# Starting credits and wait thresholds of the handshake semaphores in the front phase and the scan phase

A Trainium2 kernel in raw Bass, reviewed for correctness before it was run.

## The reference

~~~python
import numpy as np
import jax
import jax.numpy as jnp
def _softmax(x, axis=-1):
    return jax.nn.softmax(x, axis=axis)
def _gelu(x):
    return jax.nn.gelu(x, approximate=True)
def _silu(x):
    return jax.nn.silu(x)
def _sigmoid(x):
    return jax.nn.sigmoid(x)
def _layernorm(x, axis=-1, eps=1e-05):
    m = jnp.mean(x, axis=axis, keepdims=True)
    v = jnp.var(x, axis=axis, keepdims=True)
    return (x - m) / jnp.sqrt(v + eps)
def _scatter_add(tgt, idx, src, axis=0):
    return tgt.at[idx].add(src)
def _segment_sum(src, seg, n):
    return jax.ops.segment_sum(src, seg, n)
kernel_name = 'mk_flamingo_gated_d1_seqx_r4_45ef9e'
def setup_inputs(seed: int=0):
    np.random.seed(seed)
    _w = jnp.asarray
    def _rec_inputs():
        import jax
        import jax.numpy as jnp
        _rk = jax.random.key(seed)
        x = 2.818e-05 + 1 * jax.random.normal(jax.random.fold_in(_rk, 1), (4, 512, 512), jnp.float32)
        _lenS = 512 - jax.random.randint(jax.random.fold_in(_rk, 7), (4,), 0, max(1, 512 // 4) + 1, jnp.int32)
        _lenS2 = 512 - jax.random.randint(jax.random.fold_in(_rk, 8), (4,), 0, max(1, 512 // 4) + 1, jnp.int32)
        _ctx_1024P = jax.random.normal(jax.random.fold_in(_rk, 11), (4, 16, 256), jnp.float32)
        _ctx_1024c = jax.random.dirichlet(jax.random.fold_in(_rk, 511), 0.3 * jnp.ones((16,), jnp.float32), (4, 512))
        _ctx_1024t = jnp.einsum('bsk,bkd->bsd', _ctx_1024c, _ctx_1024P)
        _ctx_1024t = _ctx_1024t * jax.lax.rsqrt(jnp.mean(jnp.square(_ctx_1024t)) + 1e-12) * 0.953939
        ctx_1024 = 7.22013e-05 + 1.00017 * (_ctx_1024t + 0.3 * jax.random.normal(jax.random.fold_in(_rk, 611), (4, 512, 256), jnp.float32))
        _g = jax.random.normal(jax.random.fold_in(_rk, 9001), (2, 1), jnp.float32)
        _g = jnp.sign(_g) * jnp.maximum(jnp.abs(_g), 1.0) + (_g == 0) * 1.0
        g_xattn = _g[0]
        g_ffn = _g[1]
        return (x, ctx_1024, g_xattn, g_ffn)
    x, ctx_1024, g_xattn, g_ffn = _rec_inputs()
    def _L0_xattn_setup():
        import jax, jax.numpy as jnp
        import numpy as np
        B_, L_, D_MODEL = (4, 512, 256)
        D_STATE, D_CONV, EXPAND = (16, 4, 2)
        D_INNER = EXPAND * D_MODEL
        DT_RANK = (D_MODEL + 15) // 16
        def silu(x):
            return x * jax.nn.sigmoid(x)
        key = jax.random.key(seed)
        ks = jax.random.split(key, 10)
        f32 = jnp.float32
        hidden_states = jax.random.normal(ks[0], (B_, L_, D_MODEL), dtype=f32)
        z = jax.random.normal(ks[1], (B_, D_INNER, L_), dtype=f32)
        in_proj_w = jax.random.normal(ks[2], (D_INNER, D_MODEL), dtype=f32) * 0.02
        conv_w = jax.random.normal(ks[3], (D_INNER, 1, D_CONV), dtype=f32) * 0.1
        conv_b = jax.random.normal(ks[4], (D_INNER,), dtype=f32) * 0.02
        x_proj_w = jax.random.normal(ks[5], (DT_RANK + 2 * D_STATE, D_INNER), dtype=f32) * 0.02
        dt_proj_w = jax.random.uniform(ks[6], (D_INNER, DT_RANK), dtype=f32, minval=-DT_RANK ** (-0.5), maxval=DT_RANK ** (-0.5))
        dt = jnp.exp(jax.random.uniform(ks[7], (D_INNER,), dtype=f32, minval=np.log(0.001), maxval=np.log(0.1)))
        dt_proj_b = jnp.log(jnp.expm1(dt))
        A_log = jnp.log(jnp.broadcast_to(jnp.arange(1, D_STATE + 1, dtype=f32), (D_INNER, D_STATE)))
        D = jnp.ones((D_INNER,), f32)
        return {'hidden_states': hidden_states, 'z': z, 'in_proj_w': in_proj_w, 'conv_w': conv_w, 'conv_b': conv_b, 'x_proj_w': x_proj_w, 'dt_proj_w': dt_proj_w, 'dt_proj_b': dt_proj_b, 'A_log': A_log, 'D': D}
    _L0_xattn_all = _L0_xattn_setup()
    _L0_xattn_in = {k: v for k, v in _L0_xattn_all.items() if k in ('in_proj_w', 'conv_w', 'conv_b', 'x_proj_w', 'dt_proj_w', 'dt_proj_b', 'A_log', 'D')}
    del _L0_xattn_all
    def _L0_ffn_setup():
        import jax, jax.numpy as jnp
        import numpy as np
        N_EMBD = 512
        D_FF = 4 * N_EMBD
        BATCH, SEQ = (4, 512)
        EPS = 1e-05
        def rmsnorm(x):
            return x * jax.lax.rsqrt(jnp.mean(x * x, axis=-1, keepdims=True) + 1e-06)
        def activation_quant(x):
            scale = 127.0 / jnp.clip(jnp.max(jnp.abs(x), axis=-1, keepdims=True), EPS, None)
            return jnp.clip(jnp.round(x * scale), -128, 127) / scale
        def weight_quant(w):
            scale = 1.0 / jnp.clip(jnp.mean(jnp.abs(w)), EPS, None)
            return jnp.clip(jnp.round(w * scale), -1, 1) / scale
        def bitlinear(x, w):
            xn = rmsnorm(x)
            xq = xn + jax.lax.stop_gradient(activation_quant(xn) - xn)
            wq = w + jax.lax.stop_gradient(weight_quant(w) - w)
            return jnp.einsum('bsi,oi->bso', xq, wq)
        key = jax.random.key(seed)
        k0, k1, k2, k3 = jax.random.split(key, 4)
        x = jax.random.normal(k0, (BATCH, SEQ, N_EMBD), dtype=jnp.float32)
        s_in = 1.0 / np.sqrt(N_EMBD)
        s_ff = 1.0 / np.sqrt(D_FF)
        w1 = jax.random.normal(k1, (D_FF, N_EMBD), dtype=jnp.float32) * s_in
        w2 = jax.random.normal(k2, (D_FF, N_EMBD), dtype=jnp.float32) * s_in
        w3 = jax.random.normal(k3, (N_EMBD, D_FF), dtype=jnp.float32) * s_ff
        return {'x': x, 'w1': w1, 'w2': w2, 'w3': w3}
    _L0_ffn_all = _L0_ffn_setup()
    _L0_ffn_in = {k: v for k, v in _L0_ffn_all.items() if k in ('w1', 'w2', 'w3')}
    del _L0_ffn_all
    return {'x': x, 'ctx_1024': ctx_1024, 'g_xattn': g_xattn, 'g_ffn': g_ffn, 'L0_xattn_in_proj_w': _L0_xattn_in['in_proj_w'], 'L0_xattn_conv_w': _L0_xattn_in['conv_w'], 'L0_xattn_conv_b': _L0_xattn_in['conv_b'], 'L0_xattn_x_proj_w': _L0_xattn_in['x_proj_w'], 'L0_xattn_dt_proj_w': _L0_xattn_in['dt_proj_w'], 'L0_xattn_dt_proj_b': _L0_xattn_in['dt_proj_b'], 'L0_xattn_A_log': _L0_xattn_in['A_log'], 'L0_xattn_D': _L0_xattn_in['D'], 'L0_ffn_w1': _L0_ffn_in['w1'], 'L0_ffn_w2': _L0_ffn_in['w2'], 'L0_ffn_w3': _L0_ffn_in['w3']}
def reference(x, ctx_1024, g_xattn, g_ffn, L0_xattn_in_proj_w, L0_xattn_conv_w, L0_xattn_conv_b, L0_xattn_x_proj_w, L0_xattn_dt_proj_w, L0_xattn_dt_proj_b, L0_xattn_A_log, L0_xattn_D, L0_ffn_w1, L0_ffn_w2, L0_ffn_w3):
    import jax
    import jax.numpy as jnp
    def _L0_xattn_ref(hidden_states, z, in_proj_w, conv_w, conv_b, x_proj_w, dt_proj_w, dt_proj_b, A_log, D):
        import jax, jax.numpy as jnp
        import numpy as np
        B_, L_, D_MODEL = (4, 512, 256)
        D_STATE, D_CONV, EXPAND = (16, 4, 2)
        D_INNER = EXPAND * D_MODEL
        DT_RANK = (D_MODEL + 15) // 16
        def silu(x):
            return x * jax.nn.sigmoid(x)
        Bsz, L, _ = hidden_states.shape
        d_inner, _, d_conv = conv_w.shape
        dt_rank = dt_proj_w.shape[1]
        d_state = A_log.shape[1]
        x = jnp.einsum('bld,ed->bel', hidden_states, in_proj_w)
        xc = jax.lax.conv_general_dilated(x, conv_w, window_strides=(1,), padding=[(d_conv - 1, 0)], feature_group_count=d_inner, dimension_numbers=('NCH', 'OIH', 'NCH'))
        x = silu(xc + conv_b[None, :, None])
        x_dbl = jnp.einsum('bdl,ed->bel', x, x_proj_w)
        dt_low, Bm, Cm = jnp.split(x_dbl, [dt_rank, dt_rank + d_state], axis=1)
        dt = jnp.einsum('brl,dr->bdl', dt_low, dt_proj_w)
        dt = jax.nn.softplus(dt + dt_proj_b[None, :, None])
        A = -jnp.exp(A_log)
        dt_t = jnp.moveaxis(dt, -1, 0)
        B_t = jnp.moveaxis(Bm, -1, 0)
        C_t = jnp.moveaxis(Cm, -1, 0)
        u_t = jnp.moveaxis(x, -1, 0)
        def step(state, inp):
            d, b, c, u = inp
            dA = jnp.exp(d[..., None] * A)
            state = state * dA + (d * u)[..., None] * b[:, None, :]
            y = jnp.einsum('bdn,bn->bd', state, c)
            return (state, y)
        state0 = jnp.zeros((Bsz, d_inner, d_state), x.dtype)
        _, ys = jax.lax.scan(step, state0, (dt_t, B_t, C_t, u_t))
        y = jnp.moveaxis(ys, 0, 2)
        y = y + D[None, :, None] * x
        y = y * silu(z)
        return jnp.swapaxes(y, 1, 2)
    def _L0_ffn_ref(x, w1, w2, w3):
        import jax, jax.numpy as jnp
        import numpy as np
        N_EMBD = 512
        D_FF = 4 * N_EMBD
        BATCH, SEQ = (4, 512)
        EPS = 1e-05
        def rmsnorm(x):
            return x * jax.lax.rsqrt(jnp.mean(x * x, axis=-1, keepdims=True) + 1e-06)
        def activation_quant(x):
            scale = 127.0 / jnp.clip(jnp.max(jnp.abs(x), axis=-1, keepdims=True), EPS, None)
            return jnp.clip(jnp.round(x * scale), -128, 127) / scale
        def weight_quant(w):
            scale = 1.0 / jnp.clip(jnp.mean(jnp.abs(w)), EPS, None)
            return jnp.clip(jnp.round(w * scale), -1, 1) / scale
        def bitlinear(x, w):
            xn = rmsnorm(x)
            xq = xn + jax.lax.stop_gradient(activation_quant(xn) - xn)
            wq = w + jax.lax.stop_gradient(weight_quant(w) - w)
            return jnp.einsum('bsi,oi->bso', xq, wq)
        h = jax.nn.silu(bitlinear(x, w1)) * bitlinear(x, w2)
        return bitlinear(h, w3)
    x = x + jnp.tanh(g_xattn[0]) * _L0_xattn_ref(ctx_1024, _layernorm(x, axis=-1), L0_xattn_in_proj_w, L0_xattn_conv_w, L0_xattn_conv_b, L0_xattn_x_proj_w, L0_xattn_dt_proj_w, L0_xattn_dt_proj_b, L0_xattn_A_log, L0_xattn_D)
    x = x + jnp.tanh(g_ffn[0]) * _L0_ffn_ref(_layernorm(x, axis=-1), L0_ffn_w1, L0_ffn_w2, L0_ffn_w3)
    return x
_drawn_inputs = setup_inputs
def setup_inputs(seed=0):
    import zlib
    import numpy as np
    out = dict(_drawn_inputs(seed))
    spreads = {'L0_xattn_D': (1.0, 0.6)}
    factors = {'L0_xattn_conv_b': 3.946,
     'L0_xattn_x_proj_w': 8.0,
     'L0_xattn_dt_proj_w': 8.0,
     'L0_xattn_dt_proj_b': 8.0,
     'L0_xattn_A_log': 8.0}
    for name, (base, spread) in spreads.items():
        noise = np.random.default_rng([zlib.crc32(name.encode()), seed]).standard_normal(out[name].shape)
        drawn = base * np.exp(spread * noise) if base else spread * noise
        out[name] = jnp.asarray(drawn.astype(out[name].dtype))
    for name, factor in factors.items():
        out[name] = (out[name] * factor).astype(out[name].dtype)
    return out
~~~

## The kernel before

This version passed the check below.

~~~python
from contextlib import ExitStack
import concourse.bass as bass
from concourse import mybir
from concourse.alu_op_type import AluOpType as ALU
ACT = mybir.ActivationFunctionType
AX = mybir.AxisListType
F32 = mybir.dt.float32
BF16 = mybir.dt.bfloat16
U8 = mybir.dt.uint8
P = 128
NB, L, DM = 4, 512, 512
DC = 256
NS, RANK = 16, 16
NE = DM // P
KC = DC // P
FF = 2048
KF = FF // P
NCH = FF // 512
TAPS = 4
WCOLS = DM * FF // P
GN = 2
STEPS = 8
GROUPS = NS // GN
MAGIC = 12582912.0
SMALL_E = 0.015625
POOL_M1 = (1, 3, 5, 7)
class Line:
    def __init__(self, sem, book, name):
        self.sem, self.marks, self.per = sem, book.setdefault(name, {}), book.get(name + " per turn", 1)
        self.book, self.name = book, name
        self.base = self.n = 0
    def turn(self, index):
        self.base, self.n = index * self.per, 0
        return self
    def did(self, ins, mark=None):
        ins.then_inc(self.sem, 1)
        self.n += 1
        if mark is not None:
            self.marks[mark] = self.n
        self.book[self.name + " per turn"] = max(self.n, self.book.get(self.name + " per turn", 0))
    def own(self, eng):
        eng.wait_ge(self.sem, self.base + self.n)
    def need(self, eng, mark, index):
        eng.wait_ge(self.sem, index * self.per + self.marks.get(mark, 1))
def build(nc, book, x, ctx_t, in_w, xp_w, dt_w, weights, consts, out):
    u_dram = nc.dram_tensor("u_scratch", [NB, P, NE, L], F32).ap()
    bc_dram = nc.dram_tensor("bc_scratch", [NB, 2 * NS, L], F32).ap()
    with ExitStack() as ctx:
        def sb(name, shape, dt=F32):
            return ctx.enter_context(nc.sbuf_tensor(name, shape, dt))
        def sem(name):
            return ctx.enter_context(nc.semaphore(name))
        def line(name):
            return Line(sem("s_" + name), book, name)
        wq = sb("wq", [P, 3, WCOLS], BF16)
        dt_all = sb("dt_all", [P, NB, NE, L])
        du_all = sb("du_all", [P, NB, NE, L])
        arena = sb("arena", [P, 22528])
        cst = sb("cst", [P, 96])
        ident = sb("ident", [P, P])
        ident_b = sb("ident_b", [P, P], BF16)
        diag_d = sb("diag_d", [P, NE, P])
        sm = sb("sm", [P, 256])
        banks = [ctx.enter_context(nc.psum_tensor(f"bank{i}", [P, 512], F32)) for i in range(8)]
        def view(at, *shape):
            n = 1
            for m in shape:
                n *= m
            v = arena[:, at:at + n]
            if len(shape) == 2:
                v = v.rearrange("p (a b) -> p a b", a=shape[0])
            if len(shape) == 3:
                v = v.rearrange("p (a b c) -> p a b c", a=shape[0], b=shape[1])
            return v
        dA = [view(0, GN, L), view(1024, GN, L)]
        dBu = [view(2048, GN, L), view(3072, GN, L)]
        hh = [view(4096, GN, L), view(5120, GN, L)]
        bb = [view(6144, GN, L), view(7168, GN, L)]
        cc = [view(8192, GN, L), view(9216, GN, L)]
        x2 = view(10240, NE, L)
        xin = view(12288, NE, L)
        ubuf = view(14336, NE, L)
        hbuf = view(16384, NCH, 512)
        th = [view(18432, 512), view(18944, 512)]
        hq = view(19456, 1024).bitcast(BF16)
        hqT = view(20480, 1024).bitcast(BF16).rearrange("p (a b) -> p a b", a=KF)
        xq = view(21504, 256).bitcast(BF16)
        xqT = view(21760, 256).bitcast(BF16).rearrange("p (a b) -> p a b", a=NE)
        xc = view(22016, 512)
        raw = view(0, WCOLS)
        ctx_sb = view(8192, KC, L)
        ipw = view(9216, KC, DM)
        ee = view(10240, NE, L)
        ln = view(14336, NE, L)
        poly = view(16384, NE, L)
        mask = view(18432, 512).bitcast(U8).rearrange("p (a b) -> p a b", a=NE)
        xpad = [view(18944, 516), view(19460, 516)]
        acc = [view(19976, 512), view(20488, 512)]
        xd = view(21000, 512)
        dtw = view(21512, DM)
        xpw = view(22024, NE, RANK + 2 * NS)
        cw = cst[:, 0:16].rearrange("p (e k) -> p e k", e=NE)
        cb, dtb, dskip = cst[:, 16:20], cst[:, 20:24], cst[:, 24:28]
        a_neg = cst[:, 28:92].rearrange("p (e n) -> p e n", e=NE)
        gates = cst[:, 92:94]
        col = iter(range(256))
        def small(n=1):
            a = next(col)
            for _ in range(n - 1):
                next(col)
            return sm[:, a:a + n]
        one, magic, nhalf = small(), small(), small(16)
        wsum, wabs, wmean, winv = small(8), small(), small(3), small()
        bn6 = small(24).rearrange("p (a b) -> p a b", a=4)
        mv4 = small(8).rearrange("p (a b) -> p a b", a=4)
        xmv = small(32).rearrange("p (a b) -> p a b", a=16)
        rstd, zbias, rstd_h, zbias_h = small(16), small(16), small(16), small(16)
        gx_h, m1d, m2d, g3d = small(), small(), small(), small()
        st6, mv, am, v1, cfac, amx, ri, cs, sa, sbv, sah, kk, k2 = (
            small(6), small(2), small(), small(), small(), small(), small(), small(), small(), small(),
            small(), small(), small())
        amh, ssq, am1, ss1, v2, rh, amhx, csh, fin = (
            small(4), small(4), small(), small(), small(), small(), small(), small(), small(2))
        ones = diag_d[:, 0, :]
        d_cst, d_ctx, d_w, d_x = sem("d_cst"), sem("d_ctx"), sem("d_w"), sem("d_x")
        d_bw, d_uw = sem("d_bw"), sem("d_uw")
        d_b = [sem("d_b0"), sem("d_b1")]
        d_c = [sem("d_c0"), sem("d_c1")]
        d_u, d_xin, d_out = sem("d_u"), sem("d_xin"), sem("d_out")
        s_prep, s_prep_a, s_id, s_du, s_xst = (
            sem("s_prep"), sem("s_prep_a"), sem("s_id"), sem("s_du"), sem("s_xst"))
        FV, FA, FP, FG = line("front_vector"), line("front_scalar"), line("front_tensor"), line("front_pool")
        WV, WA, WP = line("weight_vector"), line("weight_scalar"), line("weight_tensor")
        s_exp, s_m1v, s_m1p, s_scan, s_m2, s_sum, s_seed = (
            sem("s_exp"), sem("s_m1v"), sem("s_m1p"), sem("s_scan"), sem("s_m2"), sem("s_sum"), sem("s_seed"))
        YV, YA, YP = line("gate_vector"), line("gate_scalar"), line("gate_tensor")
        MV, MA, MP, MG = line("mlp_vector"), line("mlp_scalar"), line("mlp_tensor"), line("mlp_pool")
        s_fin = sem("s_fin")
        s_gone = sem("s_gone")
        def plain(eng):
            eng.sem_inc(s_gone, 1)
        def front_tensor(pe, b):
            FP.turn(b)
            pe.wait_ge(d_ctx, 16 * (b + 1))
            for e in range(NE):
                if e >= 2:
                    FA.need(pe, f"ev{e - 2}", b)
                for k in range(KC):
                    mm = pe.matmul(banks[e % 2][:, :], ipw[:, k, e * P:(e + 1) * P], ctx_sb[:, k, :],
                                   start=(k == 0), stop=(k == KC - 1))
                FP.did(mm, f"in{e}")
            for e in range(NE):
                FV.need(pe, f"u{e}", b)
                mm = pe.matmul(banks[2][0:RANK + 2 * NS, :], xpw[:, e, :], du_all[:, b, e, :],
                               start=(e == 0), stop=(e == NE - 1))
            FP.did(mm, "xp")
            FA.need(pe, "xd", b)
            for e in range(NE):
                FP.did(pe.matmul(banks[3 + e][:, :], dtw[0:RANK, e * P:(e + 1) * P], xd[0:RANK, :],
                                 start=True, stop=True), f"dt{e}")
        def front_scalar_a(act, b):
            FA.turn(b)
            def evac(e):
                FP.need(act, f"in{e}", b)
                if e >= 2:
                    FV.need(act, f"u{e - 2}", b)
                act.activation(xpad[e % 2][:, 3:3 + L], banks[e % 2][:, :], ACT.Copy)
                FA.did(act.activation(acc[e % 2], banks[e % 2][:, :], ACT.Identity,
                                      bias=cb[:, e:e + 1], scale=cw[:, e, 3:4]), f"ev{e}")
            def tanh(e):
                FV.need(act, f"conv{e}", b)
                FA.did(act.activation(banks[3 + e][:, :], acc[e % 2], ACT.Tanh), f"th{e}")
            evac(0)
            evac(1)
            tanh(0)
            evac(2)
            tanh(1)
            evac(3)
            tanh(2)
            tanh(3)
            FP.need(act, "xp", b)
            act.wait_ge(d_bw, 16 * b)
            FA.did(act.activation(xd[0:RANK + 2 * NS, :], banks[2][0:RANK + 2 * NS, :], ACT.Copy), "xd")
        def front_scalar_b(act, b):
            for e in range(NE):
                FP.need(act, f"dt{e}", b)
                act.activation(ee[:, e, :], banks[3 + e][:, :], ACT.Abs, bias=dtb[:, e:e + 1])
                FA.did(act.activation(dt_all[:, b, e, :], banks[3 + e][:, :], ACT.Relu,
                                      bias=dtb[:, e:e + 1]), f"relu{e}")
            FA.own(act)
            FA.did(act.activation(ee, ee, ACT.Exp, scale=-1.0), "ee")
            FA.own(act)
            FA.did(act.activation(ln, ee, ACT.Ln, bias=one, scale=1.0), "ln")
        def front_vector_a(v, b):
            FV.turn(b)
            def conv(e):
                FA.need(v, f"ev{e}", b)
                for k in (2, 1, 0):
                    if k < 2:
                        FV.own(v)
                    FV.did(v.scalar_tensor_tensor(out=acc[e % 2], in0=xpad[e % 2][:, k:k + L],
                                                  scalar=cw[:, e, k:k + 1], in1=acc[e % 2],
                                                  op0=ALU.mult, op1=ALU.add), f"conv{e}")
            def silu(e):
                FA.need(v, f"th{e}", b)
                FV.did(v.scalar_tensor_tensor(out=du_all[:, b, e, :], in0=banks[3 + e][:, :], scalar=1.0,
                                              in1=acc[e % 2], op0=ALU.add, op1=ALU.mult), f"u{e}")
            conv(0)
            conv(1)
            silu(0)
            conv(2)
            silu(1)
            conv(3)
            silu(2)
            silu(3)
            v.wait_ge(d_x, 16 * (b + 1))
            for e in range(NE):
                FV.did(v.bn_stats(bn6[:, e, :], xin[:, e, :]))
            FV.own(v)
            plain(v)
            for e in range(NE):
                FV.did(v.bn_aggr(mv4[:, e, :], bn6[:, e, :]))
            FV.own(v)
            v.tensor_copy(xmv[:, bass.ds(4 * b, 4), :], mv4).then_inc(s_xst, 1)
        def front_vector_b(v, b):
            FA.need(v, "ee", b)
            FV.did(v.tensor_scalar(mask, ee, SMALL_E, None, ALU.is_lt))
            FA.need(v, "ln", b)
            FG.need(v, "poly", b)
            FV.own(v)
            plain(v)
            FV.did(v.copy_predicated(ln, mask, poly))
            FV.own(v)
            FV.did(v.tensor_tensor(dt_all[:, b, :, :], dt_all[:, b, :, :], ln, ALU.add), "dt")
        def front_pool(g, b):
            FG.turn(b)
            FA.need(g, "ee", b)
            plain(g)
            FG.did(g.tensor_scalar(poly, ee, 1.0 / 3.0, -0.5, ALU.mult, ALU.add))
            FG.own(g)
            FG.did(g.tensor_tensor(poly, poly, ee, ALU.mult))
            FG.own(g)
            plain(g)
            FG.did(g.tensor_scalar(poly, poly, 1.0, 1.0, ALU.mult, ALU.add))
            FG.own(g)
            FG.did(g.tensor_tensor(poly, poly, ee, ALU.mult), "poly")
            FV.need(g, "dt", b)
            g.wait_ge(d_uw, 16 * (b + 1))
            plain(g)
            g.tensor_tensor(du_all[:, b, :, :], du_all[:, b, :, :], dt_all[:, b, :, :], ALU.mult).then_inc(s_du, 1)
        WC = WCOLS // 8
        def weight_scalar_sum(act, w):
            WA.turn(w)
            act.wait_ge(d_w, 16 * (w + 1))
            for c in range(8):
                WA.did(act.activation(wq[:, w, c * WC:(c + 1) * WC], raw[:, c * WC:(c + 1) * WC], ACT.Abs,
                                      accum_out=wsum[:, c:c + 1]), "sum")
        def weight_tensor(pe, w):
            WP.turn(w)
            WA.need(pe, "sum", w)
            WP.did(pe.matmul(banks[7][:, 0:8], ones, wsum, start=True, stop=True), "total")
        def weight_vector_mean(v, w):
            WV.turn(w)
            WP.need(v, "total", w)
            WV.did(v.reduce_sum(wabs, banks[7][:, 0:8], AX.X))
            WV.own(v)
            WV.did(v.tensor_scalar(wabs, wabs, 1.0 / (DM * FF), 1e-5, ALU.mult, ALU.max))
            WV.own(v)
            WV.did(v.tensor_copy(wmean[:, bass.ds(w, 1)], wabs))
            WV.did(v.reciprocal(winv, wabs), "inv")
        def weight_scalar_round(act, w):
            WV.need(act, "inv", w)
            for c in range(4):
                s = slice(c * 2 * WC, (c + 1) * 2 * WC)
                WA.did(act.activation(raw[:, s], raw[:, s], ACT.Identity, bias=magic, scale=winv), f"r{c}")
        def weight_vector_clip(v, w):
            for c in range(4):
                s = slice(c * 2 * WC, (c + 1) * 2 * WC)
                WA.need(v, f"r{c}", w)
                WV.did(v.tensor_scalar(raw[:, s], raw[:, s], MAGIC + 1.0, MAGIC - 1.0, ALU.min, ALU.max))
                WV.own(v)
                WV.did(v.tensor_scalar(wq[:, w, s], raw[:, s], MAGIC, None, ALU.subtract), "quant")
        with nc.Block() as block:
            @block.sync
            def _(sp):
                sp.dma_start(cst[:, 0:94], consts).then_inc(d_cst, 16)
                sp.dma_start(ctx_sb, ctx_t[0]).then_inc(d_ctx, 16)
                sp.dma_start(ipw, in_w).then_inc(d_cst, 16)
                sp.dma_start(xpw, xp_w).then_inc(d_cst, 16)
                sp.dma_start(dtw[0:RANK, :], dt_w).then_inc(d_cst, 16)
                sp.dma_start(xin, x[0].rearrange("(e p) f -> p e f", p=P)).then_inc(d_x, 16)
                sp.dma_start(raw, weights[0]).then_inc(d_w, 16)
                def scratch(b):
                    FV.need(sp, "u3", b)
                    sp.wait_ge(s_du, b)
                    sp.dma_start(u_dram[b], du_all[:, b, :, :]).then_inc(d_uw, 16)
                    FA.need(sp, "xd", b)
                    sp.dma_start(bc_dram[b], xd[RANK:RANK + 2 * NS, :]).then_inc(d_bw, 16)
                def turn(b):
                    FP.need(sp, "in3", b)
                    sp.dma_start(ctx_sb, ctx_t[b + 1]).then_inc(d_ctx, 16)
                    scratch(b)
                    sp.wait_ge(s_xst, b + 1)
                    sp.dma_start(xin, x[b + 1].rearrange("(e p) f -> p e f", p=P)).then_inc(d_x, 16)
                with sp.Fori(0, 2) as b:
                    turn(b)
                    WV.need(sp, "quant", b)
                    sp.dma_start(raw, weights[b + 1]).then_inc(d_w, 16)
                turn(2)
                scratch(3)
                sp.wait_ge(d_uw, 16 * NB)
                sp.wait_ge(d_bw, 16 * NB)
            @block.gpsimd
            def _(g):
                g.memset(ident[:, :], 0.0).then_inc(s_id, 1)
                g.wait_ge(s_id, 1)
                g.affine_select(out=ident[:, :], in_=ident[:, :], compare_op=ALU.not_equal, fill=1.0,
                                base=0, pattern=[[-1, P]], channel_multiplier=1).then_inc(s_id, 1)
                with g.Fori(0, NB) as b:
                    front_pool(g, b)
                g.wait_ge(s_xst, NB + 1)
                g.tensor_tensor(rstd, rstd_h, nhalf, ALU.pow).then_inc(s_id, 1)
                g.wait_ge(s_id, 3)
            @block.scalar
            def _(act):
                act.wait_ge(s_prep, 2)
                act.activation(a_neg, a_neg, ACT.Exp).then_inc(s_prep_a, 1)
                act.activation(gates, gates, ACT.Tanh).then_inc(s_prep_a, 1)
                with act.Fori(0, 3) as b:
                    front_scalar_a(act, b)
                    weight_scalar_sum(act, b)
                    weight_scalar_round(act, b)
                    front_scalar_b(act, b)
                front_scalar_a(act, 3)
                front_scalar_b(act, 3)
            @block.tensor
            def _(pe):
                pe.wait_ge(d_cst, 64)
                pe.wait_ge(s_prep, 2)
                with pe.Fori(0, 3) as b:
                    front_tensor(pe, b)
                    weight_tensor(pe, b)
                front_tensor(pe, 3)
            @block.vector
            def _(v):
                v.memset(one, 1.0)
                v.memset(magic, MAGIC)
                v.memset(nhalf, -0.5)
                v.memset(ones, 1.0)
                v.memset(xpad[0][:, 0:3], 0.0)
                v.memset(xpad[1][:, 0:3], 0.0).then_inc(s_prep, 1)
                v.wait_ge(d_cst, 64)
                v.tensor_scalar(cst[:, 0:20], cst[:, 0:20], 0.5, None, ALU.mult).then_inc(s_prep, 1)
                v.wait_ge(s_prep, 2)
                with v.Fori(0, 3) as b:
                    front_vector_a(v, b)
                    weight_vector_mean(v, b)
                    weight_vector_clip(v, b)
                    front_vector_b(v, b)
                front_vector_a(v, 3)
                v.wait_ge(s_xst, NB)
                v.tensor_scalar(rstd_h, xmv[:, :, 1], 1e-5, None, ALU.add).then_inc(s_xst, 1)
                front_vector_b(v, 3)
                v.wait_ge(s_prep_a, 2)
                v.tensor_scalar(a_neg, a_neg, -1.0, None, ALU.mult)
                v.tensor_scalar(gx_h, gates[:, 0:1], 0.5, None, ALU.mult)
                v.tensor_scalar(m1d, wmean[:, 0:1], 1.0 / 127.0, None, ALU.mult)
                v.tensor_scalar(m2d, wmean[:, 1:2], 1.0 / 127.0, None, ALU.mult)
                v.scalar_tensor_tensor(out=g3d, in0=wmean[:, 2:3], scalar=1.0 / 127.0, in1=gates[:, 1:2],
                                       op0=ALU.mult, op1=ALU.mult)
                v.wait_ge(s_id, 2)
                v.tensor_copy(ident_b[:, :], ident[:, :])
                for e in range(NE):
                    v.tensor_scalar(diag_d[:, e, :], ident[:, :], dskip[:, e:e + 1], None, ALU.mult)
                v.wait_ge(s_id, 3)
                v.scalar_tensor_tensor(out=zbias, in0=xmv[:, :, 0], scalar=-1.0, in1=rstd,
                                       op0=ALU.mult, op1=ALU.mult).then_inc(s_prep, 1)
                v.wait_ge(s_prep, 3)
                v.tensor_scalar(rstd_h, rstd, 0.5, None, ALU.mult)
                v.tensor_scalar(zbias_h, zbias, 0.5, None, ALU.mult).then_inc(s_prep, 1)
                v.wait_ge(s_prep, 4)
                v.memset(dA[0][:, :, 0:1], 0.0)
                v.memset(dA[1][:, :, 0:1], 0.0).then_inc(s_prep, 1)
                v.wait_ge(s_prep, 5)
        def m1(eng, b, q, s, s_done):
            k, d = 32 * b + 8 * q + s, s % NE
            eng.wait_ge(d_b[s // NE], 16 * (4 * b + q + 1))
            plain(eng)
            ins = eng.tensor_tensor(dBu[s % 2], du_all[:, b, d, :].unsqueeze(1).to_broadcast([P, GN, L]),
                                    bb[s // NE], ALU.mult)
            ins.then_inc(s_done, 1)
        N_POOL, N_VEC = len(POOL_M1), STEPS - len(POOL_M1)
        def step_vector(v, b, q, s):
            k = 32 * b + 8 * q + s
            if s not in POOL_M1:
                v.wait_ge(s_scan, k)
                m1(v, b, q, s, s_m1v)
                done = N_VEC * (4 * b + q) + len([i for i in range(s + 1) if i not in POOL_M1])
                v.wait_ge(s_m1v, done)
            else:
                v.wait_ge(s_m1p, N_POOL * (4 * b + q) + len([i for i in POOL_M1 if i <= s]))
            v.wait_ge(s_exp, k + 1)
            v.wait_ge(s_sum, k)
            v.tensor_tensor_scan(hh[s % 2].rearrange("p a b -> p (a b)"), dA[s % 2].rearrange("p a b -> p (a b)"),
                                 dBu[s % 2].rearrange("p a b -> p (a b)"), 0.0, ALU.mult, ALU.add).then_inc(s_scan, 1)
        def step_pool(g, b, q, s):
            k = 32 * b + 8 * q + s
            if s + 1 in POOL_M1:
                g.wait_ge(s_scan, k + 1)
                m1(g, b, q, s + 1, s_m1p)
            g.wait_ge(s_scan, k + 2)
            g.wait_ge(d_c[s // NE], 16 * (4 * b + q + 1))
            g.tensor_tensor(hh[s % 2], hh[s % 2], cc[s // NE], ALU.mult).then_inc(s_m2, 1)
        def step_tensor(pe, b, q, s):
            k, d = 32 * b + 8 * q + s, s % NE
            pe.wait_ge(s_m2, k + 1)
            for j in range(GN):
                mm = pe.matmul(banks[d][:, :], ident[:, :], hh[s % 2][:, j, :], start=False, stop=False,
                               skip_group_check=True)
            mm.then_inc(s_sum, 1)
        def exps(act, b, q, s):
            k, d = 32 * b + 8 * q + s, s % NE
            act.wait_ge(s_scan, k)
            for j in range(GN):
                n = q * 2 * GN + (s // NE) * GN + j
                ins = act.activation(dA[s % 2][:, j, 1:L], dt_all[:, b, d, 1:L], ACT.Exp,
                                     scale=a_neg[:, d, bass.ds(n, 1)])
            ins.then_inc(s_exp, 1)
        def seed_tensor(pe, b):
            pe.wait_ge(d_u, 16 * (b + 1))
            for d in range(NE):
                mm = pe.matmul(banks[d][:, :], diag_d[:, d, :], ubuf[:, d, :], start=True, stop=False,
                               skip_group_check=True)
            mm.then_inc(s_seed, 1)
        def gate_scalar(act, b):
            YA.turn(b)
            act.wait_ge(s_seed, b + 1)
            act.wait_ge(d_xin, 16 * (b + 1))
            for d in range(NE):
                act.activation(hbuf[:, d, :], xin[:, d, :], ACT.Identity,
                               bias=zbias[:, bass.ds(4 * b + d, 1)], scale=rstd[:, bass.ds(4 * b + d, 1)])
                YA.did(act.activation(ubuf[:, d, :], xin[:, d, :], ACT.Tanh,
                                      bias=zbias_h[:, bass.ds(4 * b + d, 1)],
                                      scale=rstd_h[:, bass.ds(4 * b + d, 1)]), f"z{d}")
        def gate_vector(v, b):
            YV.turn(b)
            for d in range(NE):
                YA.need(v, f"z{d}", b)
                YV.did(v.scalar_tensor_tensor(out=ubuf[:, d, :], in0=ubuf[:, d, :], scalar=1.0,
                                              in1=hbuf[:, d, :], op0=ALU.add, op1=ALU.mult), f"sz{d}")
            for d in range(NE):
                v.wait_ge(s_sum, 32 * b + 32 - NE + d + 2)
                if d == 0:
                    YV.own(v)
                YV.did(v.tensor_tensor(hbuf[:, d, :], banks[d][:, :], ubuf[:, d, :], ALU.mult), f"g{d}")
            for t in range(NE):
                YP.need(v, f"t{t}", b)
                YV.did(v.scalar_tensor_tensor(out=x2[:, t, :], in0=banks[6 + t % 2][:, :], scalar=gx_h,
                                              in1=xin[:, t, :], op0=ALU.mult, op1=ALU.add), f"x{t}")
        def gate_tensor(pe, b):
            YP.turn(b)
            YV.need(pe, "g3", b)
            for t in range(NE):
                if t >= 2:
                    YV.need(pe, f"x{t - 2}", b)
                for d in range(NE):
                    mm = pe.transpose(banks[6 + t % 2][:, d * P:(d + 1) * P],
                                      hbuf[:, d, t * P:(t + 1) * P], ident[:, :])
                YP.did(mm, f"t{t}")
        bankA, bankB, bankT, bankO = banks[4], banks[5], banks[6][:, :].bitcast(BF16), banks[7]
        w1q = wq[:, 0, :].rearrange("p (k n) -> p k n", k=NE)
        w2q = wq[:, 1, :].rearrange("p (k n) -> p k n", k=NE)
        w3q = wq[:, 2, :].rearrange("p (k n) -> p k n", k=KF)
        def mlp_vector(v, i, q, s):
            def did(ins, mark=None):
                MV.did(ins, mark)
                MV.own(v)
            if s == 0:
                MV.turn(i)
                did(v.bn_stats(st6, x2[:, q, :]))
                plain(v)
                did(v.bn_aggr(mv, st6))
                MV.did(v.tensor_scalar(v1, mv[:, 1:2], 1.0 + 1e-6, 1e-11, ALU.mult, ALU.add), "v1")
                did(v.tensor_scalar(xc, x2[:, q, :], mv[:, 0:1], None, ALU.subtract))
                did(v.tensor_reduce(am, xc, AX.X, ALU.max, apply_absolute_value=True))
            if s == 1:
                MG.need(v, "cfac", i)
                did(v.tensor_scalar(amx, am, cfac, 1e-5, ALU.mult, ALU.max))
                did(v.reciprocal(ri, amx))
                did(v.tensor_scalar(cs, ri, cfac, 127.0, ALU.mult, ALU.mult))
                did(v.tensor_scalar(xc, xc, cs, MAGIC, ALU.mult, ALU.add))
                MV.did(v.tensor_scalar(xq, xc, MAGIC, None, ALU.subtract), "xq")
                MV.did(v.tensor_scalar(sa, amx, m1d, None, ALU.mult))
                did(v.tensor_scalar(sbv, amx, m2d, None, ALU.mult))
                MV.did(v.tensor_scalar(sah, sa, 0.5, None, ALU.mult), "sah")
                did(v.tensor_scalar(kk, sa, sbv, 0.5, ALU.mult, ALU.mult))
                MV.did(v.tensor_scalar(k2, kk, kk, None, ALU.mult))
            if 2 <= s < 2 + NCH:
                c = s - 2
                MA.need(v, f"th{c}", i)
                did(v.scalar_tensor_tensor(out=th[c % 2], in0=th[c % 2], scalar=1.0, in1=bankA[:, :],
                                           op0=ALU.add, op1=ALU.mult))
                did(v.tensor_tensor(hbuf[:, c, :], th[c % 2], bankB[:, :], ALU.mult), f"h{c}")
                MV.did(v.tensor_reduce(amh[:, c:c + 1], hbuf[:, c, :], AX.X, ALU.max, apply_absolute_value=True))
            if s == 6:
                MV.own(v)
                did(v.tensor_reduce(am1, amh, AX.X, ALU.max))
                MA.need(v, f"sq{NCH - 1}", i)
                did(v.tensor_reduce(ss1, ssq, AX.X, ALU.add))
                did(v.tensor_scalar(ss1, ss1, k2, 1.0 / FF, ALU.mult, ALU.mult))
                MV.did(v.tensor_scalar(v2, ss1, 1e-6, None, ALU.add), "v2")
            if s == 7:
                MG.need(v, "rh", i)
                did(v.tensor_scalar(rh, rh, kk, None, ALU.mult))
                did(v.tensor_scalar(amhx, am1, rh, 1e-5, ALU.mult, ALU.max))
                did(v.reciprocal(ri, amhx))
                did(v.tensor_scalar(csh, ri, rh, 127.0, ALU.mult, ALU.mult))
                did(v.tensor_scalar(fin[:, 0:1], amhx, g3d, None, ALU.mult))
                hall = hbuf.rearrange("p a b -> p (a b)")
                did(v.tensor_scalar(hall, hall, csh, MAGIC, ALU.mult, ALU.add))
                MV.did(v.tensor_scalar(hq, hall, MAGIC, None, ALU.subtract), "hq")
        def mlp_last(v, i, q):
            MP.need(v, "o", i)
            v.scalar_tensor_tensor(out=x2[:, q, :], in0=bankO[:, :], scalar=fin[:, 0:1], in1=x2[:, q, :],
                                   op0=ALU.mult, op1=ALU.add).then_inc(s_fin, 1)
        def mlp_pool(g, i, s):
            if s == 0:
                MG.turn(i)
                MV.need(g, "v1", i)
                MG.did(g.tensor_tensor(cfac, v1, nhalf[:, 0:1], ALU.pow), "cfac")
            if s == 6:
                MV.need(g, "v2", i)
                MG.did(g.tensor_tensor(rh, v2, nhalf[:, 0:1], ALU.pow), "rh")
        def mlp_scalar(act, i, s):
            if s == 1:
                MA.turn(i)
                MP.need(act, "xT", i)
                MA.did(act.activation(xqT.rearrange("p a b -> p (a b)"), bankT[:, 0:512], ACT.Copy), "xqT")
            if 2 <= s < 2 + NCH:
                c = s - 2
                if c == 0:
                    MV.need(act, "sah", i)
                if c >= 2:
                    MV.need(act, f"h{c - 2}", i)
                MP.need(act, f"ab{c}", i)
                MA.did(act.activation(th[c % 2], bankA[:, :], ACT.Tanh, scale=sah), f"th{c}")
            if 3 <= s < 3 + NCH:
                c = s - 3
                MV.need(act, f"h{c}", i)
                MA.did(act.activation(hq[:, c * 512:(c + 1) * 512], hbuf[:, c, :], ACT.Square,
                                      accum_out=ssq[:, c:c + 1]), f"sq{c}")
            if s == 7:
                for half in range(2):
                    MP.need(act, f"hT{half}", i)
                    MA.did(act.activation(hqT[:, 8 * half:8 * half + 8, :].rearrange("p a b -> p (a b)"), bankT,
                                          ACT.Copy), f"hqT{half}")
        def mlp_tensor(pe, i, s):
            if s == 1:
                MP.turn(i)
                MV.need(pe, "xq", i)
                for k in range(NE):
                    mm = pe.transpose(bankT[:, k * P:(k + 1) * P], xq[:, k * P:(k + 1) * P], ident_b[:, :])
                MP.did(mm, "xT")
            if 2 <= s < 2 + NCH:
                c = s - 2
                if c == 0:
                    MA.need(pe, "xqT", i)
                else:
                    MV.need(pe, f"h{c - 1}", i)
                for bank, w in ((bankA, w1q), (bankB, w2q)):
                    for k in range(NE):
                        mm = pe.matmul(bank[:, :], xqT[:, k, :], w[:, k, c * 512:(c + 1) * 512],
                                       start=(k == 0), stop=(k == NE - 1))
                MP.did(mm, f"ab{c}")
            if s == 7:
                MV.need(pe, "hq", i)
                for half in range(2):
                    if half:
                        MA.need(pe, "hqT0", i)
                    for k in range(8):
                        f = 8 * half + k
                        mm = pe.transpose(bankT[:, k * P:(k + 1) * P], hq[:, f * P:(f + 1) * P], ident_b[:, :])
                    MP.did(mm, f"hT{half}")
                MA.need(pe, "hqT1", i)
                for f in range(KF):
                    mm = pe.matmul(bankO[:, :], hqT[:, f, :], w3q[:, f, :], start=(f == 0), stop=(f == KF - 1))
                MP.did(mm, "o")
        def quarter_scalar(act, b, q, scan, mlp):
            for s in range(STEPS):
                if scan:
                    exps(act, b, q, s)
                if mlp:
                    mlp_scalar(act, 4 * b + q - 4, s)
        def quarter_vector(v, b, q, scan, mlp, last):
            for s in range(STEPS):
                if scan:
                    step_vector(v, b, q, s)
                if s == 0 and last:
                    mlp_last(v, 4 * b + q - 5, q - 1)
                if mlp:
                    mlp_vector(v, 4 * b + q - 4, q, s)
        def quarter_pool(g, b, q, scan, mlp):
            for s in range(STEPS):
                if mlp:
                    mlp_pool(g, 4 * b + q - 4, s)
                if scan:
                    step_pool(g, b, q, s)
        def quarter_tensor(pe, b, q, scan, mlp):
            for s in range(STEPS):
                if mlp:
                    mlp_tensor(pe, 4 * b + q - 4, s)
                if scan:
                    step_tensor(pe, b, q, s)
        def store(sp, b, q):
            sp.wait_ge(s_fin, 4 * b + q + 1)
            sp.dma_start(out[b].rearrange("(e p) f -> e p f", p=P)[q], x2[:, q, :]).then_inc(d_out, 16)
        def load_states(sp, b, q):
            for half in range(2):
                sp.wait_ge(s_m2, 32 * b + 8 * q + NE * half - NE)
                n = q * 2 * GN + half * GN
                for dst, row, done in ((bb[half], 0, d_b[half]), (cc[half], NS, d_c[half])):
                    sp.dma_start(dst, bc_dram[b, bass.ds(row + n, GN), :].unsqueeze(0).to_broadcast([P, GN, L]))\
                        .then_inc(done, 16)
        with nc.Block() as block:
            @block.sync
            def _(sp):
                def load_states_first():
                    for half in range(2):
                        for dst, row, done in ((bb[half], 0, d_b[half]), (cc[half], NS, d_c[half])):
                            n = row + half * GN
                            sp.dma_start(dst, bc_dram[0, n:n + GN, :].unsqueeze(0).to_broadcast([P, GN, L]))\
                                .then_inc(done, 16)
                sp.dma_start(ubuf, u_dram[0]).then_inc(d_u, 16)
                load_states_first()
                sp.dma_start(xin, x[0].rearrange("(e p) f -> p e f", p=P)).then_inc(d_xin, 16)
                with sp.Fori(1, NE) as q:
                    load_states(sp, 0, q)
                with sp.Fori(1, NB) as b:
                    load_states(sp, b, 0)
                    YV.need(sp, "x3", b - 1)
                    sp.dma_start(ubuf, u_dram[b]).then_inc(d_u, 16)
                    sp.dma_start(xin, x[b].rearrange("(e p) f -> p e f", p=P)).then_inc(d_xin, 16)
                    with sp.Fori(1, NE) as q:
                        load_states(sp, b, q)
                        store(sp, b - 1, q - 1)
                    store(sp, b - 1, NE - 1)
                with sp.Fori(0, NE) as q:
                    store(sp, NB - 1, q)
                sp.wait_ge(d_out, 16 * NB * NE)
            @block.scalar
            def _(act):
                with act.Fori(0, NE) as q:
                    quarter_scalar(act, 0, q, True, False)
                gate_scalar(act, 0)
                with act.Fori(1, NB) as b:
                    with act.Fori(0, NE) as q:
                        quarter_scalar(act, b, q, True, True)
                    gate_scalar(act, b)
                with act.Fori(0, NE) as q:
                    quarter_scalar(act, NB, q, False, True)
            @block.vector
            def _(v):
                v.memset(fin[:, 1:2], 0.0).then_inc(s_scan, 1)
                with v.Fori(0, NE) as q:
                    quarter_vector(v, 0, q, True, False, False)
                gate_vector(v, 0)
                with v.Fori(1, NB) as b:
                    quarter_vector(v, b, 0, True, True, False)
                    with v.Fori(1, NE) as q:
                        quarter_vector(v, b, q, True, True, True)
                    mlp_last(v, 4 * b - 1, NE - 1)
                    v.wait_ge(d_out, 16 * 4 * b)
                    gate_vector(v, b)
                quarter_vector(v, NB, 0, False, True, False)
                with v.Fori(1, NE) as q:
                    quarter_vector(v, NB, q, False, True, True)
                mlp_last(v, NB * NE - 1, NE - 1)
            @block.gpsimd
            def _(g):
                with g.Fori(0, NE) as q:
                    quarter_pool(g, 0, q, True, False)
                with g.Fori(1, NB) as b:
                    with g.Fori(0, NE) as q:
                        quarter_pool(g, b, q, True, True)
                with g.Fori(0, NE) as q:
                    quarter_pool(g, NB, q, False, True)
            @block.tensor
            def _(pe):
                seed_tensor(pe, 0)
                pe.nop().then_inc(s_sum, 1)
                with pe.Fori(0, NE) as q:
                    quarter_tensor(pe, 0, q, True, False)
                gate_tensor(pe, 0)
                with pe.Fori(1, NB) as b:
                    seed_tensor(pe, b)
                    with pe.Fori(0, NE) as q:
                        quarter_tensor(pe, b, q, True, True)
                    gate_tensor(pe, b)
                with pe.Fori(0, NE) as q:
                    quarter_tensor(pe, NB, q, False, True)
def kernel(**inputs):
    import numpy as np
    import concourse.bacc as bacc
    from concourse.bass_utils import run_bass_kernel_spmd
    def blocks(a, n):
        return np.ascontiguousarray(a.reshape(n, P, -1).transpose(1, 0, 2).reshape(P, -1))
    g = {k: np.asarray(v) for k, v in inputs.items()}
    arrays = {
        "x": np.ascontiguousarray(g["x"]),
        "ctx_t": np.stack([blocks(g["ctx_1024"][b].T, KC) for b in range(NB)]).reshape(NB, P, KC, L),
        "in_w": blocks(g["L0_xattn_in_proj_w"].T, KC).reshape(P, KC, DM),
        "xp_w": blocks(g["L0_xattn_x_proj_w"].T, NE).reshape(P, NE, RANK + 2 * NS),
        "dt_w": np.ascontiguousarray(g["L0_xattn_dt_proj_w"].T),
        "weights": np.stack([blocks(g["L0_ffn_w1"].T, NE), blocks(g["L0_ffn_w2"].T, NE),
                             blocks(g["L0_ffn_w3"].T, KF)]),
        "consts": np.concatenate([
            blocks(g["L0_xattn_conv_w"].reshape(DM, TAPS), NE), blocks(g["L0_xattn_conv_b"], NE),
            blocks(g["L0_xattn_dt_proj_b"], NE), blocks(g["L0_xattn_D"], NE),
            blocks(g["L0_xattn_A_log"], NE),
            np.broadcast_to(g["g_xattn"].reshape(1, 1), (P, 1)),
            np.broadcast_to(g["g_ffn"].reshape(1, 1), (P, 1))], axis=1),
    }
    book = {}
    for _ in range(2):
        nc = bacc.Bacc("TRN2", target_bir_lowering=False, num_devices=1)
        args = [nc.dram_tensor(n, list(a.shape), F32, kind="ExternalInput").ap() for n, a in arrays.items()]
        out = nc.dram_tensor("out", [NB, L, DM], F32, kind="ExternalOutput").ap()
        build(nc, book, *args, out)
    r = run_bass_kernel_spmd(nc, [arrays], core_ids=[0])
    return r.results[0]["out"]
~~~

## The change

The change gives four handshake semaphores (`s_scan`, `s_sum`, `s_du`, `d_bw`) one more unit of starting credit, posted as explicit semaphore increments at the head of the engine programs. Every wait on those four rises by the same unit, so no first trip waits for zero and each trip keeps its distance to the work it depends on. The dummy `memset` and the dummy `nop` that carried the old credits are replaced by plain `sem_inc` calls. The arithmetic, the buffers and the order of the pipeline stay as they were.

~~~diff
--- before.py
+++ after.py
@@ -178,9 +178,9 @@
             evac(3)
             tanh(2)
             tanh(3)
             FP.need(act, "xp", b)
-            act.wait_ge(d_bw, 16 * b)
+            act.wait_ge(d_bw, 16 * (b + 1))
             FA.did(act.activation(xd[0:RANK + 2 * NS, :], banks[2][0:RANK + 2 * NS, :], ACT.Copy), "xd")
         def front_scalar_b(act, b):
             for e in range(NE):
                 FP.need(act, f"dt{e}", b)
@@ -282,8 +282,9 @@
                 WV.did(v.tensor_scalar(wq[:, w, s], raw[:, s], MAGIC, None, ALU.subtract), "quant")
         with nc.Block() as block:
             @block.sync
             def _(sp):
+                sp.sem_inc(d_bw, 16)
                 sp.dma_start(cst[:, 0:94], consts).then_inc(d_cst, 16)
                 sp.dma_start(ctx_sb, ctx_t[0]).then_inc(d_ctx, 16)
                 sp.dma_start(ipw, in_w).then_inc(d_cst, 16)
                 sp.dma_start(xpw, xp_w).then_inc(d_cst, 16)
@@ -291,9 +292,9 @@
                 sp.dma_start(xin, x[0].rearrange("(e p) f -> p e f", p=P)).then_inc(d_x, 16)
                 sp.dma_start(raw, weights[0]).then_inc(d_w, 16)
                 def scratch(b):
                     FV.need(sp, "u3", b)
-                    sp.wait_ge(s_du, b)
+                    sp.wait_ge(s_du, b + 1)
                     sp.dma_start(u_dram[b], du_all[:, b, :, :]).then_inc(d_uw, 16)
                     FA.need(sp, "xd", b)
                     sp.dma_start(bc_dram[b], xd[RANK:RANK + 2 * NS, :]).then_inc(d_bw, 16)
                 def turn(b):
@@ -308,12 +309,13 @@
                     sp.dma_start(raw, weights[b + 1]).then_inc(d_w, 16)
                 turn(2)
                 scratch(3)
                 sp.wait_ge(d_uw, 16 * NB)
-                sp.wait_ge(d_bw, 16 * NB)
+                sp.wait_ge(d_bw, 16 * (NB + 1))
             @block.gpsimd
             def _(g):
                 g.memset(ident[:, :], 0.0).then_inc(s_id, 1)
+                g.sem_inc(s_du, 1)
                 g.wait_ge(s_id, 1)
                 g.affine_select(out=ident[:, :], in_=ident[:, :], compare_op=ALU.not_equal, fill=1.0,
                                 base=0, pattern=[[-1, P]], channel_multiplier=1).then_inc(s_id, 1)
                 with g.Fori(0, NB) as b:
@@ -392,24 +394,24 @@
         N_POOL, N_VEC = len(POOL_M1), STEPS - len(POOL_M1)
         def step_vector(v, b, q, s):
             k = 32 * b + 8 * q + s
             if s not in POOL_M1:
-                v.wait_ge(s_scan, k)
+                v.wait_ge(s_scan, k + 1)
                 m1(v, b, q, s, s_m1v)
                 done = N_VEC * (4 * b + q) + len([i for i in range(s + 1) if i not in POOL_M1])
                 v.wait_ge(s_m1v, done)
             else:
                 v.wait_ge(s_m1p, N_POOL * (4 * b + q) + len([i for i in POOL_M1 if i <= s]))
             v.wait_ge(s_exp, k + 1)
-            v.wait_ge(s_sum, k)
+            v.wait_ge(s_sum, k + 1)
             v.tensor_tensor_scan(hh[s % 2].rearrange("p a b -> p (a b)"), dA[s % 2].rearrange("p a b -> p (a b)"),
                                  dBu[s % 2].rearrange("p a b -> p (a b)"), 0.0, ALU.mult, ALU.add).then_inc(s_scan, 1)
         def step_pool(g, b, q, s):
             k = 32 * b + 8 * q + s
             if s + 1 in POOL_M1:
-                g.wait_ge(s_scan, k + 1)
+                g.wait_ge(s_scan, k + 2)
                 m1(g, b, q, s + 1, s_m1p)
-            g.wait_ge(s_scan, k + 2)
+            g.wait_ge(s_scan, k + 3)
             g.wait_ge(d_c[s // NE], 16 * (4 * b + q + 1))
             g.tensor_tensor(hh[s % 2], hh[s % 2], cc[s // NE], ALU.mult).then_inc(s_m2, 1)
         def step_tensor(pe, b, q, s):
             k, d = 32 * b + 8 * q + s, s % NE
@@ -419,9 +421,9 @@
                                skip_group_check=True)
             mm.then_inc(s_sum, 1)
         def exps(act, b, q, s):
             k, d = 32 * b + 8 * q + s, s % NE
-            act.wait_ge(s_scan, k)
+            act.wait_ge(s_scan, k + 1)
             for j in range(GN):
                 n = q * 2 * GN + (s // NE) * GN + j
                 ins = act.activation(dA[s % 2][:, j, 1:L], dt_all[:, b, d, 1:L], ACT.Exp,
                                      scale=a_neg[:, d, bass.ds(n, 1)])
@@ -448,9 +450,9 @@
                 YA.need(v, f"z{d}", b)
                 YV.did(v.scalar_tensor_tensor(out=ubuf[:, d, :], in0=ubuf[:, d, :], scalar=1.0,
                                               in1=hbuf[:, d, :], op0=ALU.add, op1=ALU.mult), f"sz{d}")
             for d in range(NE):
-                v.wait_ge(s_sum, 32 * b + 32 - NE + d + 2)
+                v.wait_ge(s_sum, 32 * b + 32 - NE + d + 3)
                 if d == 0:
                     YV.own(v)
                 YV.did(v.tensor_tensor(hbuf[:, d, :], banks[d][:, :], ubuf[:, d, :], ALU.mult), f"g{d}")
             for t in range(NE):
@@ -659,9 +661,9 @@
                 with act.Fori(0, NE) as q:
                     quarter_scalar(act, NB, q, False, True)
             @block.vector
             def _(v):
-                v.memset(fin[:, 1:2], 0.0).then_inc(s_scan, 1)
+                v.sem_inc(s_scan, 2)
                 with v.Fori(0, NE) as q:
                     quarter_vector(v, 0, q, True, False, False)
                 gate_vector(v, 0)
                 with v.Fori(1, NB) as b:
@@ -686,9 +688,9 @@
                     quarter_pool(g, NB, q, False, True)
             @block.tensor
             def _(pe):
                 seed_tensor(pe, 0)
-                pe.nop().then_inc(s_sum, 1)
+                pe.sem_inc(s_sum, 2)
                 with pe.Fori(0, NE) as q:
                     quarter_tensor(pe, 0, q, True, False)
                 gate_tensor(pe, 0)
                 with pe.Fori(1, NB) as b:
~~~

## The check

The check is the build for the chip, then a run in the instruction-level simulator with its race detector on. The run must end, and the outputs must be finite and agree with the reference within bounds. The ways it can end:

A. it passes
B. a data race: two accesses to the same memory (SBUF, PSUM or DRAM) that nothing orders, a PSUM bank conflict among them
C. a semaphore race: a wait that different increments can meet, or an increment or clear that is not ordered with a wait and can change what the wait sees
D. deadlock or hang: instructions wait on each other for ever, whether the build finds the cycle, the simulator stops, or the run times out
E. NaN or inf turns up in an output or on the way
F. wrong values: finite, but they differ from the reference by more than the check allows
G. a read of memory that was never written or still holds another tile's data, or an access out of bounds
H. the build refuses the kernel: no space, an operand or instruction that the hardware rules do not allow, or a check of the builder such as low-precision accumulation
I. the chip stops the program with an error

## The review, before the run

The change touches only semaphore counts, so the main risk is one wait or credit shifted without its partner. Each semaphore is recounted here over all its trips.

**`s_scan`.** The credit goes from 1 to 2 through `v.sem_inc(s_scan, 2)`. Only the scan adds to it afterwards, one per step.
- `step_vector` waits `k + 1`, so at least k-1 scans are done. Scan k-2, the last reader of `dBu[s % 2]`, has finished.
- `exps` waits `k + 1`, which gives the same guarantee for `dA[s % 2]`.
- `step_pool` waits `k + 2` before `m1` of step k+1. That means k scans done, so scan k-1 has released `dBu[(s + 1) % 2]`.
- `step_pool` then waits `k + 3`, so scan k has written `hh`.
- These are all the waits on `s_scan`, and each keeps its old distance.

**`s_sum`.** The credit goes from 1 to 2 through `pe.sem_inc(s_sum, 2)`.
- `step_vector` waits `k + 1`, so k-1 sums are done and the TensorE read of `hh[s % 2]` from step k-2 is over.
- `gate_vector` needs step 32b+28+d summed, which is 32b+29+d sums plus 2, or 32b+31+d. The line `32 * b + 32 - NE + d + 3` gives 32b+31+d.

**First trip of the scan phase.** At k=0 the vector engine now needs `s_sum >= 1`, where it needed 0 before. TensorE posts that after `seed_tensor(pe, 0)`, which waits only for the `ubuf` load from sync. Scalar needs `s_scan >= 1`, which is the vector engine's first instruction. No cycle arises.

**`s_du`.** `g.sem_inc(s_du, 1)` runs before the gpsimd loop.
- `scratch(b)` waits `b + 1`, so b products are done, as before.
- The product of turn 0 waits `d_uw >= 16`, posted by a DMA that follows the wait for 1. Only the credit can meet that first wait.

**`d_bw`.** `sp.sem_inc(d_bw, 16)` is the first sync instruction.
- Scalar waits `16 * (b + 1)`, so b stores of `bc_dram` have landed before `xd` is overwritten.
- The store of turn b is issued only after `FA.need(sp, "xd", b)`, hence after scalar's wait of that turn. No other increment can meet the wait.
- The closing wait is `16 * (NB + 1)` = 80, equal to 16 plus four stores of 16.

**Order among increments.** A `sem_inc` is sequencer work that does not wait for engine completion. Each credit comes before any engine or DMA increment of its semaphore in the same engine's program. No `s_scan`, `s_sum`, `s_du` or `d_bw` increment is pending when its credit fires, so the sums are unambiguous.

**Dropped edges.** The removed `memset` on `fin[:, 1:2]` used to order earlier vector work before scalar at k=1 and pool at k=0.
- Vector work of the first block is closed by `v.wait_ge(s_prep, 5)` and the block boundary. Scalar at k=0 already relied on that, because its wait was for zero.
- `fin[:, 1:2]` is never read, and `fin[:, 0:1]` is written at s == 7 before `mlp_last`. No unwritten read appears.
- The removed `nop` touched no memory.

**Unchanged and safe.**
- PSUM banks 0-3 are seeded again only after `YV.need(pe, "g3", b)`.
- Reloads of `bb` and `cc` hang on `s_m2`, which has no credit.
- `Line` marks and per-turn counts are unaffected, because no `did` call moved.
- Shapes, dtypes and numerics are identical to the version that passed.

**Least trusted place.** `sp.sem_inc(d_bw, 16)` puts an engine increment on a semaphore that DMAs also raise. The Trainium skill's DMA page advises a dedicated semaphore that is 0 at first DMA use, and here it is 16. The full count of 16 per DMA still means landed data, because the credit is a whole multiple and posted earlier on the issuing engine. Only a builder or detector rule against mixing could object. `sem_inc` itself is already used on vector and gpsimd through `plain`, though only with a step of 1.

Chances: A 0.85, B 0.02, C 0.04, D 0.03, E 0.005, F 0.01, G 0.01, H 0.03, I 0.005.

Forecast: A

## The result

The version passed the check.

## Which parts matter

Each of these was run through the same check:

- the change without its part at lines 295 to 312 (from `sp.wait_ge(s_du, b)`) of the kernel before: failed with a semaphore race ("SemaphoreRace: SP (I-93) increments semaphore 105:d_uw from 16 to 32 and is not ordered after Pool (I-183)'s wait for it >= 16, which can be met by SP (I-93) (incremented it to 16) and also by this update: on hardware the wait may pass after either.")
- the change without its part at lines 403 to 411 (from `v.wait_ge(s_sum, k)`) of the kernel before: failed with a data race ("RaceCondition: Single-core race (core 0) / READ(arena) without proper synchronization with prior op WRITE(arena) which is DVE instruction #173, but this READ is only synchronized with DVE instructions through #171. / Prior Instruction I-1685 : DVE TensorScalarPtr wait:S[s_sum]>=R[DVE_tmp_1666] out=[dt.float32@arena_set+4096:[[22528, 128], [1, 1024]]] in=[dt.float32@arena_set:[[22528, 128], [1, 1024]], 0, dt.float32@arena_set+2048:[[22528, 128], [1, 1024]]] op0=AluOpType.mult reverse0=False op1=AluOpType.add reverse1=False apply_transpose=False is_tensor_")
- the change without its part at lines 663 to 690 (from `v.memset(fin[:, 1:2], 0.0).then_inc(s_scan, 1)`) of the kernel before: deadlocked ("DeadlockException: Deadlock detected! / simulate(): machine quiescent with 14 timeline(s) still parked — deadlock: /   core 0 I-1691: parked on SemWait { wait: SyncWait { sync_type: semaphore, id: 130, ant_name: Some("s_sum"), wait_mode: sem_ge_reg, wait_value: None, wait_reg: Some("DVE_tmp_1687") }, receive_overhead_ns: 7 }")

## Why

The change holds because every credit and every wait on a semaphore moved by the same step, so each wait still asks for the same completed work. The three runs with a part left out each break that pairing, and each fails.

**`s_du` and, behind it, `d_uw`.** With the credit `g.sem_inc(s_du, 1)`, `sp.wait_ge(s_du, b + 1)` asks for b finished products in `scratch(b)`. Each product follows Pool's `g.wait_ge(d_uw, 16 * (b + 1))`. The next store into `u_dram` therefore cannot raise `d_uw` until that wait has passed.

In the run without lines 295 to 312, the wait stays at b while the credit remains. The wait in `scratch(1)` is then for 1, which the credit alone meets, so SP may issue the second store before Pool's first wait. The tool reported just this: SP "increments semaphore 105:d_uw from 16 to 32 and is not ordered after Pool (I-183)'s wait for it >= 16". The Trainium skill's DMA page explains the danger: a DMA raises its semaphore piece by piece, so two DMAs in flight on one semaphore can fill each other's count. The same part also put the closing `d_bw` wait back to `16 * NB`, which the credit and three stores would meet. The report says nothing of that.

**Pool's read of `hh`.** With a credit of 2, `g.wait_ge(s_scan, k + 3)` means k + 1 scans, so scan k has written `hh[s % 2]` before Pool multiplies it by `cc`.

In the run without lines 403 to 411, Pool waits `k + 2`, which is only k scans. The report names a READ of the arena that is not ordered after a DVE write. That write goes to offset 4096, which is `hh[0]`, with `dA[0]` and `dBu[0]` as inputs, so it is an even-step scan. The printed text does not name the reading engine. By the counts, Pool's product is the natural reader.

The same part loosened two other waits. Pool's `m1` would wait `k + 1`, one scan too few for `dBu`. The scan would wait `s_sum >= k`, one sum too few for `hh`. The printed message shows the scan's wait on `s_sum` but blames neither.

**The credits of 2.** In the run without lines 663 to 690, both credits stay at 1 under the raised waits. Scan 0 still runs: `s_sum` is 1 and `s_scan` becomes 2. Pool also finishes `m1` for step 1. The three engines then stop.
- In `step_pool` for step 0, Pool waits for `s_scan >= 3`, which needs scan 1.
- In `step_vector` for step 1, the vector engine waits for `s_sum >= 2`, which needs sum 0.
- In `step_tensor` for step 0, TensorE waits for `s_m2 >= 1`, which follows Pool's wait.

The tool reports a deadlock with a wait on `s_sum` through a DVE register among the parked ones, which agrees with this count.

**`d_bw`.** Credit 16 and `act.wait_ge(d_bw, 16 * (b + 1))` give b landed stores. The store of turn b comes after `FA.need(sp, "xd", b)`, so no later increment can meet that wait. Not run: with only the scalar wait left low, `xd` could be overwritten while the previous store still reads it. Also not run: without the credit, scalar's first turn would wait for a store that itself waits for `xd`.

**Not settled.** No run tested the waits in `exps` or `gate_vector`, the first wait of `step_vector`, or the `s_du` and `d_bw` credits, each alone. Their safety rests on the counts and on the full version passing.

## On a chip

The Trainium skill's DMA page requires a dedicated semaphore that is 0 at first DMA use, and `sp.sem_inc(d_bw, 16)` makes `d_bw` 16 before the first store raises it. The simulator accepts this, but nothing shown says how a chip treats it.

## The review in hindsight

The review was right. The deciding step was the recount of each semaphore with its credit, such as "`step_pool` then waits `k + 3`, so scan k has written `hh`", and 16(NB + 1) = 80 for the closing wait. The left-out runs agree with its counts for the parts of the `s_scan`, `s_sum` and `s_du` pairings that they undid.

There is one real gap. On `s_du` the review said "so b products are done, as before" and asked what can meet the wait for the first trip only. It did not say what that wait protects. It keeps SP's next `d_uw` increment behind Pool's `d_uw` wait, and the run without that part failed on `d_uw`. The lines `sp.dma_start(u_dram[b], du_all[:, b, :, :]).then_inc(d_uw, 16)` and `g.wait_ge(d_uw, 16 * (b + 1))` show it. The conclusion was unaffected.

The doubt over a credit on a semaphore that DMAs also raise was kept small, and the pass closed it for the simulator.

## What to carry to other kernels

When a starting credit changes, recount every wait on that semaphore and subtract the new credit, including closing waits and waits on other engines. A wait left one too low can race, and a credit left one too small under raised waits can deadlock within the first steps. Check also which other semaphore the wait keeps in order, since a loose wait on one can surface as a race on another. Check that, where a wait counts only the first of the DMAs on a shared semaphore and not their total, no other can raise it before that wait has passed, unless the issuing engine has itself waited for the first.
